# A change to a kernel

A Trainium2 kernel in Tile for eight cores. Each change is traced through the code before it is run; then its result is given, and at the end why.

## The inputs

From the reference program:

~~~python
kernel_name = 'mk_decoder_preln_d1_seqx_r4_e6a87b'
~~~

The reference program's inputs, by name, type and shape, before any split over the cores:

~~~text
x: bfloat16 [4, 512, 512]
ctx_2048: bfloat16 [4, 512, 512]
L0_attn_Wk: bfloat16 [512, 512]
L0_attn_Wv: bfloat16 [512, 512]
L0_attn_Wr: bfloat16 [512, 512]
L0_attn_Wo: bfloat16 [512, 512]
L0_attn_tm_k: bfloat16 [1, 1, 512]
L0_attn_tm_v: bfloat16 [1, 1, 512]
L0_attn_tm_r: bfloat16 [1, 1, 512]
L0_attn_time_decay: bfloat16 [512]
L0_attn_time_first: bfloat16 [512]
L0_attn_ln_g: bfloat16 [512]
L0_attn_ln_b: bfloat16 [512]
L0_xattn_w: bfloat16 [512]
L0_xattn_u: bfloat16 [512]
L0_ffn_gate_w: bfloat16 [1408, 512]
L0_ffn_up_w: bfloat16 [1408, 512]
L0_ffn_down_w: bfloat16 [512, 1408]
L0_ffn_gate_s: bfloat16 [1408]
L0_ffn_up_s: bfloat16 [1408]
L0_ffn_down_s: bfloat16 [512]
~~~

## The kernel

This version passes the check below. Parts that the changes do not touch are left out, as marked.

~~~python
import numpy as np
from concourse import mybir
import concourse.bass as bass
from concourse import masks
A = mybir.AluOpType
F = mybir.ActivationFunctionType
F32 = mybir.dt.float32
BF = mybir.dt.bfloat16
GROUPS = [list(range(8))]
P, C, T, NJ, H = 128, 4, 256, 11, 128
IS, IH, HS = 176, 88, 64
EPS = 1e-5
BIG = 1.0e38
SHIFT = 20.0
def input_shard_spec():
    tok = (("core_a", "core_b"), "hbm", None)
    every = ("core_a", "core_b", "hbm")
    return {"x": tok, "ctx_2048": tok, "L0_ffn_gate_w": (every, None), "L0_ffn_up_w": (every, None),
            "L0_ffn_down_w": (every, None), "L0_ffn_gate_s": (every,), "L0_ffn_up_s": (every,),
            "L0_ffn_down_s": (every,)}
def kernel(tc, ins, outs):
    nc = tc.nc
    ve, sc, gp, pe, sp = nc.vector, nc.scalar, nc.gpsimd, nc.tensor, nc.sync
# ... lines 24 to 30 left out
    iota = nc.inline_tensor(np.tile(np.concatenate([np.arange(T), np.arange(H - 1, -1, -1)]).astype(np.float32), (P, 1)), name="step_table")
    with tc.sbuf_pool(name="sb", bufs=1) as sb, \
            tc.psum_pool(name="bk", bufs=5) as bkp, tc.psum_pool(name="tp", bufs=2) as tpp, tc.psum_pool(name="jk", bufs=1) as jkp, \
            tc.manual_schedule():
        shared = {"y2": "kb", "rd2": "rd", "e1": "d1", "e1v": "d2", "x2": "s1", "z3": "kbu",
                  "k2": "PL", "xc3": "xc1", "sq3": "sq1", "hdn": "nWk", "sg": "nWv", "ev": "xx", "dgc": "nWr", "rowmax": "mn", "junk2": "rl", "G": "xmWr", "wv2": "nWk", "lnd": "nWo",
                  "or10": "tWk", "or11": "tWv"}
        def bank(shape=(P, C, H), dt=F32):
            return bkp.tile(list(shape), dt, name="bk", tag="bk")
        def tp(shape, dt):
            return tpp.tile(list(shape), dt, name="tp", tag="tp")
        def st(shape, dt, name, tag=None):
            return sb.tile(list(shape), dt, name=name, tag=tag or shared.get(name, name))
        hsl = [slice(0, H), slice(H, T)]
        jkw = st([P, 512], BF, "jkw")
        jk = jkp.tile([P, 512], F32, name="jk")
        gp.memset(jkw[:], 0.0)
        def keep_warm(n):
            for _ in range(n):
                pe.matmul(jk[:], jkw[:, 0:P], jkw[:], start=True, stop=True)
        def exchange(dst, src):
            with tc.collective(replica_groups=GROUPS, shared_outs=[dst[:]], sems=1) as cc:
                n = cc.remote_dma_broadcast_einops(dst[:], src, remote_sem=cc.sems[0], repeat="R p f -> S p R f")
                cc.wait_inc(cc.sems[0], n, acquire=[dst[:]])
        xt = st([P, 2, 512], BF, "xt")
        xv = ins["x"][0].rearrange("(a p) d -> a p d", p=P)
        wn = {n: st([P, C, 512], BF, "n" + n) for n in ("Wk", "Wv", "Wr", "Wo")}
        def wload(n):
            sp.dma_start(out=wn[n][:], in_=ins["L0_attn_" + n].rearrange("(m p) d -> p m d", p=P))
# ... lines 60 to 65 left out
        def pload(eng, i):
            eng.dma_start(out=pr2[4 * i:4 * i + 4, :], in_=ins[names[i]].rearrange("(c p) -> c p", p=P))
# ... lines 68 to 70 left out
        ct = st([P, 2, 512], BF, "ct")
        gsn = st([IH, 2, 512], BF, "gsn")
        usn = st([IH, 2, 512], BF, "usn")
        dsn = st([HS, NJ * P], BF, "dsn")
        sp.dma_start(out=xt[:, 0, :], in_=xv[0])
        sc.dma_start(out=xt[:, 1, :], in_=xv[1])
# ... lines 77 to 84 left out
        sc.dma_start(out=par[:], in_=table[bass.ds(pid_a, 1), :, :].rearrange("a p f -> (a p) f"))
        sp.dma_start(out=steps[:], in_=iota[:, :])
        slot = (ve.partition_id() // 2) * 2
        ident = st([P, P], BF, "ident")
        ones = st([P, P], BF, "ones")
        eps = st([P, 1], F32, "eps")
        nhalf = st([P, 1], F32, "nhalf")
# ... lines 92 to 99 left out
        warm = st([P, 1], F32, "warm")
        sc.activation(warm[:], zero[:], F.Exp)
        bst = st([P, 2, 6], F32, "bst")
        mv = st([P, 2, 2], F32, "mv")
        v0 = st([P, 2], F32, "v0")
        rs0 = st([P, 2], F32, "rs0")
        xn = st([P, 2, 512], BF, "xn")
        tm = st([P, 12], F32, "tm")
        tmi = st([P, 2 * C], F32, "tmi")
        keep_warm(8)
        tp1 = bank([P, 12], BF)
        pe.transpose(tp1[:], pr1[:], ident[0:12, 0:12])
        sc.copy(tm[:], tp1[:])
        for a in range(2):
            ve.bn_stats(bst[:, a, :], xt[:, a, :])
            ve.bn_aggr(mv[:, a, :], bst[:, a, :])
            ve.tensor_scalar(v0[:, a:a + 1], mv[:, a, 1:2], EPS, None, A.add)
            gp.tensor_tensor(rs0[:, a:a + 1], v0[:, a:a + 1], nhalf[:], A.pow)
        nmu = st([P, 2], F32, "nmu")
        for a in range(2):
            ve.tensor_scalar(xn[:, a, :], xt[:, a, :], mv[:, a, 0:1], rs0[:, a:a + 1], A.subtract, A.mult)
            if a == 0:
                ve.tensor_scalar(tmi[:], tm[:, 0:2 * C], -1.0, 1.0, A.mult, A.add)
                ve.tensor_scalar(nmu[:], mv[:, :, 0], -1.0, None, A.mult)
        ptx = [bank([P, C, H], BF), bank([P, C, H], BF)]
        def xtrans(a):
            for c in range(C):
                pe.transpose(ptx[a][:, c, :], xn[:, a, c * P:(c + 1) * P], ident[:])
        wt = {n: st([P, C, 512], BF, "t" + n) for n in ("Wk", "Wv", "Wr", "Wo")}
        def wtrans(n, h):
            pt = tp([P, 2, 512], BF)
            for q in range(2):
                c = 2 * h + q
                for m in range(C):
                    pe.transpose(pt[:, q, m * P:(m + 1) * P], wn[n][:, m, c * P:(c + 1) * P], ident[:])
            return pt
        def wevac(n, h, pt, copy):
            copy(wt[n][:, 2 * h:2 * h + 2, :], pt[:])
        xx = st([P, C, T], BF, "xx")
        xs = st([P, C, T], BF, "xs")
        hs = st([P, C], BF, "hs")
        hr = st([P, 8, C], BF, "hr")
        diff = st([P, C, T], BF, "diff")
        xtrans(0)
        ve.tensor_copy(xx[:, :, hsl[0]], ptx[0][:])
        ve.tensor_copy(xs[:, :, 1:H + 1], ptx[0][:])
        xtrans(1)
        ve.tensor_copy(hs[:], ptx[1][:, :, H - 1])
        ve.tensor_copy(xx[:, :, hsl[1]], ptx[1][:])
        ve.tensor_copy(xs[:, :, H + 1:T], ptx[1][:, :, 0:H - 1])
        exchange(hr, hs[:])
        gp.memset(wn["Wr"][0:1, 0, 0:2], 0.0)
        gp.memset(wn["Wo"][0:1, 0, 0:2], 0.0)
        gp.memset(gsn[0:1, 0, 0:2], 0.0)
        gp.memset(ct[0:1, 0, 0:2], 0.0)
        wload("Wr")
        wload("Wo")
        sp.dma_start(out=gsn[:], in_=ins["L0_ffn_gate_w"].rearrange("(a p) d -> p a d", p=IH))
        sp.dma_start(out=usn[:], in_=ins["L0_ffn_up_w"].rearrange("(a p) d -> p a d", p=IH))
        sp.dma_start(out=dsn[:], in_=ins["L0_ffn_down_w"][:, :])
        sp.dma_start(out=ct[:], in_=ins["ctx_2048"][0].rearrange("(a p) d -> p a d", p=P))
        wk2 = st([P, C, 512], BF, "wk2")
        wv2 = st([P, C, 512], BF, "wv2")
        pq = st([P, 20], F32, "pq")
        fs = st([P, 5], F32, "fs")
        tp2 = bank([P, 25], BF)
        pe.transpose(tp2[:, 0:20], pr2[:], ident[0:20, 0:20])
        pe.transpose(tp2[0:IH, 20:24], pr3[:], ident[0:4, 0:4])
        pe.transpose(tp2[0:HS, 24:25], pr4[:], ident[0:1, 0:1])
        def ctrans(n, c, new):
            pt = new([P, 512], BF)
            for m in range(C):
                pe.transpose(pt[:, m * P:(m + 1) * P], wn[n][:, m, c * P:(c + 1) * P], ident[:])
            return pt
        def ve_scale(dst, c, pt, sk, o):
            ve.tensor_scalar(dst[:, c, :], pt[:], sk[:, o + c:o + c + 1], None, A.mult)
        def sc_scale(dst, c, pt, sk, o):
            sc.mul(dst[:, c, :], pt[:], sk[:, o + c:o + c + 1])
        kps = [bank([P, 2, T]), bank([P, 2, T])]
        def kmm(ps, w, rhs, c, first, last, ms=range(C)):
            for m in ms:
                pe.matmul(ps[m // 2][:, m % 2, :], w[:, c, m * P:(m + 1) * P], rhs[:, c, :], start=first and m % 2 == 0, stop=last and m % 2 == 1)
# ... lines 182 to 189 left out
        sc_scale(wk, 3, pk[3], tm, 0)
        ve_scale(wk2, 0, pk[0], tmi, 0)
        sc_scale(wk2, 2, pk[2], tmi, 0)
        ve_scale(wk2, 1, pk[1], tmi, 0)
        ve_scale(wk2, 3, pk[3], tmi, 0)
        ve.tensor_scalar(xs[:, :, 0], hr[:, bass.ds(slot, 1), :].rearrange("p a f -> p (a f)"), par[:, 0:1], None, A.mult)
        for c in order:
            kmm(kps, wk, xx, c, c == 0, False)
        pw = {0: ctrans("Wv", 0, tp), 1: ctrans("Wv", 1, tp)}
        sc.copy(pq[:], tp2[:, 0:20])
        sc.copy(fs[0:IH, 0:4], tp2[0:IH, 20:24])
        sc.copy(fs[0:HS, 4:5], tp2[0:HS, 24:25])
        wv = wt["Wv"]
        ve_scale(wv, 0, pw[0], tm, 4)
        ve_scale(wv2, 0, pw[0], tmi, 4)
        sc_scale(wv, 1, pw[1], tm, 4)
        def prms(n, k=C):
            return pq[:, col[n]:col[n] + k]
        kb = st([P, C, T], BF, "kb")
        for m2 in range(2):
            for i, c in enumerate((0, 1, 3, 2)):
                kmm(kps, wk2, xs, c, False, i == 3, (2 * m2, 2 * m2 + 1))
        xm = {"Wr": st([P, C, T], BF, "xmWr")}
        gp.tensor_tensor(diff[:], xx[:], xs[:], A.subtract)
        hgb = st([P, 2 * C], F32, "hgb")
        uu = st([P, 2, C], F32, "uu")
        ew = st([P, C], F32, "ew")
        eu = st([P, C], F32, "eu")
        G = st([P, C, T], BF, "G")
        Gr = st([P, C, H], BF, "Gr")
        g128 = st([P, C], F32, "g128")
        def wcol(c):
            return pq[:, col["xattn_w"] + c:col["xattn_w"] + c + 1]
        vps = [bank([P, 2, T]), bank([P, 2, T])]
        kmm(vps, wv, xx, 0, True, False)
        sc.copy(kb[:, 0:2, :], kps[0][:])
        sc_scale(wv2, 1, pw[1], tmi, 4)
        sc.copy(kb[:, 2:4, :], kps[1][:])
        kmm(vps, wv2, xs, 0, False, False)
        kmm(vps, wv, xx, 1, False, False)
        kmm(vps, wv2, xs, 1, False, False)
        pw[2] = ctrans("Wv", 2, tp)
        pw[3] = ctrans("Wv", 3, tp)
        ve_scale(wv, 2, pw[2], tm, 4)
        ve_scale(wv2, 2, pw[2], tmi, 4)
        sc_scale(wv, 3, pw[3], tm, 4)
        sc_scale(wv2, 3, pw[3], tmi, 4)
        for c in (2, 3):
            kmm(vps, wv, xx, c, False, False)
            kmm(vps, wv2, xs, c, False, c == 3)
        wr = [wtrans("Wr", 0), wtrans("Wr", 1)]
        dgf = st([IH, 4, IH], BF, "dgf")
        gp.tensor_tensor(dgf[:], ident[0:IH, 0:IH].unsqueeze(1).to_broadcast([IH, 4, IH]),
                         fs[0:IH, 0:4].unsqueeze(2).to_broadcast([IH, 4, IH]), A.mult)
        for c in range(C):
            gp.tensor_scalar(xm["Wr"][:, c, :], diff[:, c, :], tm[:, 8 + c:9 + c], 0.0, A.mult, A.add)
        def proj(n):
            ps = [bank([P, 2, T]), bank([P, 2, T])]
            for m in range(C):
                for c in range(C):
                    pe.matmul(ps[m // 2][:, m % 2, :], wt[n][:, c, m * P:(m + 1) * P], xm[n][:, c, :], start=c == 0, stop=c == C - 1)
            return ps
        PL = st([P, C, T], BF, "PL")
        for c in range(C):
            ve.tensor_tensor_scan(PL[:, c, :], zero[:, 0:1].to_broadcast([P, T]), kb[:, c, :], -BIG, A.add, A.max)
        mE = st([P, C], F32, "mE")
        mR = st([P, 8, C], F32, "mR")
        nmE = st([P, C], F32, "nmE")
        ve.tensor_copy(mE[:], PL[:, :, T - 1])
        ve.tensor_scalar(nmE[:], PL[:, :, T - 1], -1.0, None, A.mult)
        exchange(mR, mE[:])
        gp.tensor_tensor(xm["Wr"][:], xm["Wr"][:], xs[:], A.add)
        kbu = st([P, C, T], BF, "kbu")
        gp.tensor_tensor(kbu[:], kb[:], prms("attn_time_first").unsqueeze(2).to_broadcast([P, C, T]), A.add)
        vb = st([P, C, T], BF, "vb")
        ve.tensor_scalar(uu[:, 0, :], prms("xattn_u"), -60.0, 85.0, A.max, A.min)
        ve.tensor_scalar(hgb[:], pq[:, col["attn_ln_g"]:col["attn_ln_g"] + 2 * C], 0.5, None, A.mult)
        ve.tensor_scalar(uu[:, 1, :], uu[:, 0, :], 0.0, 0.5, A.max, A.mult)
        wevac("Wr", 0, wr[0], ve.tensor_copy)
        ve.tensor_scalar(uu[:, 1, :], uu[:, 1, :], -SHIFT, None, A.add)
        wsum = st([P, C], F32, "wsum")
        wmean = st([P, C], F32, "wmean")
        woc = st([P, C, 512], BF, "woc")
        def wo_unit(h):
            pt = wtrans("Wo", h)
            for q in range(2):
                c = 2 * h + q
                sc.activation(wt["Wo"][:, c, :], pt[:, q, :], F.Copy, accum_out=wsum[:, c:c + 1])
        f2l = st([P, C, T], BF, "f2l")
        cE = st([P, 2, C], F32, "cE")
        cR = st([P, 8, 2 * C], F32, "cR")
        junk = st([P, C, T], BF, "junk", "xmWk")
        for c in range(C):
            sc.activation(f2l[:, c, :], kb[:, c, :], F.Exp, bias=nmE[:, c:c + 1], accum_out=cE[:, 1, c:c + 1])
        for m2 in range(2):
            sc.copy(vb[:, 2 * m2:2 * m2 + 2, :], vps[m2][:])
        wevac("Wr", 1, wr[1], sc.copy)
        dgd = st([HS, HS], BF, "dgd")
        gp.tensor_tensor(dgd[:], ident[0:HS, 0:HS], fs[0:HS, 4:5].to_broadcast([HS, HS]), A.mult)
        gl, ul, dl = st([P, C, IS], BF, "gl"), st([P, C, IS], BF, "ul"), st([P, NJ, HS], BF, "dl")
        def share(src, dst, o):
            for h in range(2):
                pt = tp([P, 2, IS], F32)
                for q in range(2):
                    c = 2 * h + q
                    for a in range(2):
                        pe.matmul(pt[:, q, a * IH:(a + 1) * IH], src[:, a, c * P:(c + 1) * P], dgf[:, o + a, :], start=True, stop=True)
                sc.copy(dst[:, 2 * h:2 * h + 2, :], pt[:])
        def share_down():
            for j0, j1 in ((0, 8), (8, NJ)):
                pt = tp([P, j1 - j0, HS], F32)
                for j in range(j0, j1):
                    pe.matmul(pt[:, j - j0, :], dsn[:, j * P:(j + 1) * P], dgd[:], start=True, stop=True)
                sc.copy(dl[:, j0:j1, :], pt[:])
        def share_g():
            share(gsn, gl, 0)
            share(usn, ul, 2)
        rps = proj("Wr")
        mc = st([P, C], F32, "mc")
        ve.tensor_scalar(mc[:], mR[:, bass.ds(slot, 1), :].rearrange("p a f -> p (a f)"), par[:, 0:1], par[:, 2:3], A.mult, A.add)
        PP = st([P, C, T], BF, "PP")
        PS1 = st([P, C, T], BF, "PS1")
        for c in range(C):
            ve.tensor_scalar(PP[:, c, :], PL[:, c, :], mc[:, c:c + 1], None, A.max)
        ve.tensor_copy(PS1[:, :, 0], mc[:])
        d2 = st([P, C, T], BF, "d2")
        ve.tensor_tensor(d2[:], kb[:], PP[:], A.subtract)
        ve.tensor_copy(PS1[:, :, 1:T], PP[:, :, 0:T - 1])
        f2 = st([P, C, T], BF, "f2")
        sc.activation(f2[:], d2[:], F.Exp)
        d1 = st([P, C, T], BF, "d1")
        ve.tensor_tensor(d1[:], PS1[:], PP[:], A.subtract)
        f1 = st([P, C, T], BF, "f1")
        sc.activation(f1[:], d1[:], F.Exp)
        share_g()
        s1 = st([P, C, T], BF, "s1")
        for c in range(C):
            ve.tensor_tensor_reduce(out=junk[:, c, :], in0=f2l[:, c, :], in1=vb[:, c, :], scale=1.0, scalar=0.0,
                                    op0=A.mult, op1=A.add, accum_out=cE[:, 0, c:c + 1])
        exchange(cR, cE[:].rearrange("p a c -> p (a c)"))
        ve.tensor_tensor(s1[:], kbu[:], PS1[:], A.subtract)
        f2v = st([P, C, T], BF, "f2v")
        rl = st([P, C, T], BF, "rl")
        mn = st([P, C, T], BF, "mn")
        ve.tensor_tensor(f2v[:], f2[:], vb[:], A.mult)
        ve.tensor_scalar(mn[:], s1[:], 0.0, None, A.min)
        ve.tensor_scalar(rl[:], s1[:], 0.0, None, A.max)
        th = st([P, C, T], BF, "th")
        eb = st([P, C, T], BF, "eb")
        ea = st([P, C, T], BF, "ea")
        sc.activation(eb[:], mn[:], F.Exp)
        sc.activation(ea[:], rl[:], F.Exp, scale=-1.0)
        for m2 in range(2):
            sc.activation(th[:, 2 * m2:2 * m2 + 2, :], rps[m2][:], F.Tanh, scale=0.5)
        sc.preload_act_table_set("natural_log_exp_and_others")
        ev = st([P, C, T], BF, "ev")
        gT, uT, dT = st([P, C, 8, IS], BF, "gT"), st([P, C, 8, IS], BF, "uT"), st([P, 8, NJ, HS], BF, "dT")
        xcen = st([P, 2, 512], BF, "xcen")
        def gather(dst, src):
            with tc.collective(replica_groups=GROUPS, shared_outs=[dst[:]], sems=1) as cc:
                inc = sum(cc.remote_dma_broadcast_einops(dst[:, c, :, :], src[:, c, :], remote_sem=cc.sems[0], repeat="R p i -> S p R i")
                          for c in range(C))
                cc.wait_inc(cc.sems[0], inc, acquire=[dst[:]])
        gather(gT, gl)
        sc.activation(eu[:], uu[:, 0, :], F.Exp)
        deu = st([P, C, P], BF, "deu")
        gp.tensor_tensor(deu[:], ident[:].unsqueeze(1).to_broadcast([P, C, P]), eu[:].unsqueeze(2).to_broadcast([P, C, P]), A.mult)
        for a in range(2):
            gp.tensor_scalar(xcen[:, a, :], xt[:, a, :], 1.0, nmu[:, a:a + 1], A.mult, A.add)
        for h in range(2):
            gp.tensor_tensor(ev[:, :, hsl[h]], eb[:, :, hsl[h]], vb[:, :, hsl[h]], A.mult)
        ab0 = st([P, 2 * C], F32, "ab0")
        cs = cR[:, bass.ds(slot, 1), :].rearrange("p a f -> p (a f)")
        AA = st([P, C, T + 2], BF, "AA")
        BB = st([P, C, T + 2], BF, "BB")
        ve.tensor_scalar(ab0[:], cs, par[:, 0:1], None, A.mult)
        ve.tensor_scalar(ab0[:, C:], ab0[:, C:], par[:, 1:2], None, A.add)
        ve.tensor_copy(AA[:, :, 0], ab0[:, 0:C])
        ve.tensor_copy(BB[:, :, 0], ab0[:, C:])
        def scan1(S, val, o, h):
            for c in range(C):
                init = ab0[:, o + c:o + c + 1] if h == 0 else S[:, c, H:H + 1]
                ve.tensor_tensor_scan(S[:, c, 1 + h * H:1 + h * H + H], f1[:, c, hsl[h]], val[:, c, hsl[h]], init, A.mult, A.add)
        gr = st([P, C, T], BF, "gr")
        br = st([P, C, T], BF, "br")
        gp.tensor_scalar(br[:, 0, :], th[:, 0, :], hgb[:, C:C + 1], hgb[:, C:C + 1], A.mult, A.add)
        for c in range(1, C):
            gp.tensor_scalar(br[:, c, :], th[:, c, :], hgb[:, C + c:C + c + 1], hgb[:, C + c:C + c + 1], A.mult, A.add)
        gather(uT, ul)
        for c in range(C):
            gp.tensor_scalar(gr[:, c, :], th[:, c, :], hgb[:, c:c + 1], hgb[:, c:c + 1], A.mult, A.add)
        def center_wo():
            gp.tensor_scalar(wmean[:], wsum[:], -1.0 / 512.0, 0.0, A.mult, A.add)
            for c in range(C):
                gp.tensor_scalar(woc[:, c, :], wt["Wo"][:, c, :], 1.0, wmean[:, c:c + 1], A.mult, A.add)
        y = st([P, C, T], BF, "y")
        den = st([P, C, T], BF, "den")
        num = st([P, C, T], BF, "num")
        lnd = st([P, C, T], F32, "lnd")
        rd = st([P, C, T], BF, "rd")
        pden, pnum = [None] * 2, [None] * 2
        def den1(h):
            ve.tensor_tensor(den[:, :, hsl[h]], ea[:, :, hsl[h]], BB[:, :, hsl[h]], A.mult)
            pden[h] = bank()
            for c in range(C):
                pe.matmul(pden[h][:, c, :], ident[:], eb[:, c, hsl[h]], start=True, stop=False)
                pe.matmul(pden[h][:, c, :], ident[:], den[:, c, hsl[h]], start=False, stop=True)
            sc.activation(lnd[:, :, hsl[h]], pden[h][:], F.Ln)
            sc.activation(rd[:, :, hsl[h]], lnd[:, :, hsl[h]], F.Exp, scale=-1.0)
        def num1(h):
            ve.tensor_tensor(num[:, :, hsl[h]], ea[:, :, hsl[h]], AA[:, :, hsl[h]], A.mult)
            pnum[h] = bank()
            for c in range(C):
                pe.matmul(pnum[h][:, c, :], ident[:], ev[:, c, hsl[h]], start=True, stop=False)
                pe.matmul(pnum[h][:, c, :], ident[:], num[:, c, hsl[h]], start=False, stop=True)
        def y1(h):
            ve.tensor_tensor(y[:, :, hsl[h]], pnum[h][:], rd[:, :, hsl[h]], A.mult)
        class Norm:
            def __init__(self, src, name):
                self.src = src
                self.xc = st([P, C, T], BF, "xc" + name)
                self.sq = st([P, C, T], BF, "sq" + name)
                self.lv = st([P, T], F32, "lv" + name)
                self.rs = st([P, 1, T], BF, "rs" + name)
                self.ps = [None, None]
            def mean(self, h):
                self.ps[h] = bank([P, 2, H])
                for c in range(C):
                    pe.matmul(self.ps[h][:, 0, :], ones[:], self.src[:, c, hsl[h]], start=c == 0, stop=c == C - 1)
            def center(self, h):
                s = hsl[h]
                ve.tensor_tensor(self.xc[:, :, s], self.src[:, :, s], self.ps[h][:, 0:1, :].to_broadcast([P, C, H]), A.subtract)
            def var(self, h):
                s = hsl[h]
                ve.tensor_tensor(self.sq[:, :, s], self.xc[:, :, s], self.xc[:, :, s], A.mult)
                if self.ps[h] is None:
                    self.ps[h] = bank([P, 2, H])
                for c in range(C):
                    pe.matmul(self.ps[h][:, 1, :], ones[:], self.sq[:, c, s], start=c == 0, stop=c == C - 1)
                sc.activation(self.lv[:, s], self.ps[h][:, 1, :], F.Ln, bias=eps[:])
                sc.activation(self.rs[:, 0, s], self.lv[:, s], F.Exp, scale=-0.5)
            def var_pool(self, h):
                s = hsl[h]
                ve.tensor_tensor(self.sq[:, :, s], self.xc[:, :, s], self.xc[:, :, s], A.mult)
                for c in range(C):
                    pe.matmul(self.ps[h][:, 1, :], ones[:], self.sq[:, c, s], start=c == 0, stop=c == C - 1)
                ve.tensor_scalar(self.lv[:, s], self.ps[h][:, 1, :], EPS, None, A.add)
                gp.tensor_tensor(self.rs[:, 0, s], self.lv[:, s], nhalf[:].to_broadcast([P, H]), A.pow)
            def rsb(self, h):
                return self.rs[:, :, hsl[h]].to_broadcast([P, C, H])
        n1 = Norm(y, "1")
        n2 = Norm(None, "2")
        rw = st([P, C, T], BF, "rw")
        x1 = st([P, C, T], BF, "x1")
        x1p, x1c = [None, None], [None, None]
        def x1start(h, lst, w, xr, ps):
            lst[h] = ps
            for m in range(C):
                pe.matmul(lst[h][:, m, :], xr[:, h, m * P:(m + 1) * P], ident[:], start=m == 0, stop=False)
                for c in range(C):
                    pe.matmul(lst[h][:, m, :], w[:, c, m * P:(m + 1) * P], br[:, c, hsl[h]], start=False, stop=False)
        def x1end(h, lst, w):
            for m in range(C):
                for c in range(C):
                    pe.matmul(lst[h][:, m, :], w[:, c, m * P:(m + 1) * P], rw[:, c, hsl[h]], start=False, stop=m == C - 1 and c == C - 1)
        def gain(h):
            ve.tensor_tensor(rw[:, :, hsl[h]], n1.xc[:, :, hsl[h]], gr[:, :, hsl[h]], A.mult)
        def rw1(h):
            s = hsl[h]
            ve.tensor_tensor(rw[:, :, s], rw[:, :, s], n1.rsb(h), A.mult)
            x1end(h, x1c, woc)
            sc.copy(n2.xc[:, :, s], x1c[h][:])
        k2 = st([P, C, T], BF, "k2")
        def kk(h):
            ve.tensor_tensor(k2[:, :, hsl[h]], n2.xc[:, :, hsl[h]], n2.rsb(h), A.mult)
        v2 = st([P, C, T], BF, "v2")
        def exchange_dt():
            with tc.collective(replica_groups=GROUPS, shared_outs=[dT[:]], sems=1) as cc:
                n = cc.remote_dma_broadcast_einops(dT[:].rearrange("p r j i -> p r (j i)"), dl[:].rearrange("p j i -> p (j i)"),
                                                   remote_sem=cc.sems[0], repeat="R p i -> S p R i")
                cc.wait_inc(cc.sems[0], n, acquire=[dT[:]])
        scan1(BB, f2, C, 0)
        den1(0)
        wo_unit(0)
        wo_unit(1)
        share_down()
        center_wo()
        exchange_dt()
        scan1(AA, f2v, 0, 0)
        num1(0)
        scan1(BB, f2, C, 1)
        y1(0)
        n1.mean(0)
        den1(1)
        scan1(AA, f2v, 0, 1)
        n1.center(0)
        num1(1)
        n1.var(0)
        gain(0)
        x1start(0, x1c, woc, xcen, bank())
        y1(1)
        n1.mean(1)
        ptc = tp([P, C, T], BF)
        for a in range(2):
            for c in range(C):
                pe.transpose(ptc[:, c, a * P:(a + 1) * P], ct[:, a, c * P:(c + 1) * P], ident[:])
        sc.copy(v2[:], ptc[:])
        sc.activation(ew[:], prms("xattn_w"), F.Exp)
        rw1(0)
        n1.center(1)
        n1.var(1)
        x1start(1, x1c, woc, xcen, bank())
        gain(1)
        n2.var(0)
        rw1(1)
        kk(0)
        m2E = st([P, 2, C], F32, "m2E")
        m2x = st([P, C], F32, "m2x")
        m2R = st([P, 8, C], F32, "m2R")
        b1 = st([P, 2, C], F32, "b1")
        e1 = st([P, C, T], BF, "e1")
        e1v = st([P, C, T], BF, "e1v")
        PQ = [[st([P, C, H + 2], BF, "PQ%d%d" % (i, h)) for h in range(2)] for i in range(2)]
        for i in range(2):
            gp.memset(PQ[i][0][:, :, 0:1], 0.0)
        rowmax = st([P, C, H], BF, "rowmax")
        def kmax(h, dst):
            ve.tensor_tensor(rowmax[:, :, 0:64], k2[:, :, h * H:h * H + 64], k2[:, :, h * H + 64:h * H + H], A.max)
            ve.tensor_tensor(rowmax[:, :, 64:96], rowmax[:, :, 0:32], rowmax[:, :, 32:64], A.max)
            ve.tensor_reduce(dst, rowmax[:, :, 64:96], mybir.AxisListType.X, A.max)
        def bias2(h):
            ve.scalar_tensor_tensor(b1[:, h, :], m2E[:, h, :], -1.0, uu[:, 1, :], A.mult, A.subtract)
        def e2(h):
            for c in range(C):
                sc.activation(e1[:, c, hsl[h]], k2[:, c, hsl[h]], F.Exp, bias=b1[:, h, c:c + 1])
        def ev2(h):
            ve.tensor_tensor(e1v[:, :, hsl[h]], e1[:, :, hsl[h]], v2[:, :, hsl[h]], A.mult)
        def scan2(i, h):
            E = (e1v, e1)[i]
            for c in range(C):
                init = 0.0 if h == 0 else PQi[:, i, c:c + 1]
                ve.tensor_tensor_scan(PQ[i][h][:, c, 1:H + 1], ew[:, c:c + 1].to_broadcast([P, H]), E[:, c, hsl[h]], init, A.mult, A.add)
# ... lines 532 to 537 left out
        def pe2(i, h):
            n2p[i][h] = bank()
            for c in range(C):
                pe.matmul(n2p[i][h][:, c, :], deu[:, c, :], (e1v, e1)[i][:, c, hsl[h]], start=c == 0, stop=False)
                pe.matmul(n2p[i][h][:, c, :], ident[:], PQ[i][h][:, c, 0:H], start=False, stop=False)
        kmax(0, m2E[:, 0, :])
        bias2(0)
        e2(0)
        n2.var(1)
        sc.activation(g128[:], prms("xattn_w"), F.Exp, scale=float(H))
        for h in range(2):
            x1start(h, x1p, wt["Wo"], xt, tp([P, C, H], F32))
            x1end(h, x1p, wt["Wo"])
        scan2(1, 0)
        ev2(0)
        kk(1)
# ... lines 554 to 558 left out
        dmab = st([P, C], F32, "dmab")
        ve.tensor_tensor(dmab[:], m2E[:, 0, :], m2E[:, 1, :], A.subtract)
        sc.activation(fab[:], dmab[:], F.Exp)
        for c in range(C):
            sc.activation(Gr[:, c, :], rsteps, F.Exp, scale=wcol(c))
        for h in range(2):
            sc.copy(x1[:, :, hsl[h]], x1p[h][:])
        scan2(0, 0)
        pe2(1, 0)
        pe2(0, 0)
        for i in range(2):
            ve.tensor_tensor(PQi[:, i, :], PQ[i][0][:, :, H], fab[:], A.mult)
        ev2(1)
        junk2 = st([P, C, H], BF, "junk2")
        for i in range(2):
            for c in range(C):
# ... lines 575 to 591 left out
        def carry(h):
            for i in range(2):
                ve.scalar_tensor_tensor(pqc[:, h, i, :], pq2R[:, bass.ds(slot, 1), i * C:(i + 1) * C].rearrange("p a f -> p (a f)"),
                                        par[:, 0:1], fac[:, h, :], A.mult, A.mult)
        dgc = st([P, 2, 2, C, P], BF, "dgc")
        x2 = st([P, C, T], BF, "x2")
        y2 = st([P, C, T], BF, "y2")
        lnd2 = st([P, C, T], F32, "lnd2", "lnd")
        rd2 = st([P, C, T], BF, "rd2")
        def fix_den(h):
            for c in range(C):
                sc.mul(dgc[:, h, 1, c, :], ident[:], pqc[:, h, 1, c:c + 1])
                pe.matmul(n2p[1][h][:, c, :], dgc[:, h, 1, c, :], G[:, c, hsl[h]], start=False, stop=c == C - 1)
            sc.activation(lnd2[:, :, hsl[h]], n2p[1][h][:], F.Ln)
            sc.activation(rd2[:, :, hsl[h]], lnd2[:, :, hsl[h]], F.Exp, scale=-1.0)
        def fix_num(h):
            for c in range(C):
                ve.tensor_scalar(dgc[:, h, 0, c, :], ident[:], pqc[:, h, 0, c:c + 1], None, A.mult)
                pe.matmul(n2p[0][h][:, c, :], dgc[:, h, 0, c, :], G[:, c, hsl[h]], start=False, stop=c == C - 1)
        n3 = Norm(x2, "3")
        z3 = st([P, C, T], BF, "z3")
        def yy(h):
            s = hsl[h]
            ve.tensor_tensor(y2[:, :, s], n2p[0][h][:], rd2[:, :, s], A.mult)
        def xx2(h):
            s = hsl[h]
            ve.tensor_tensor(x2[:, :, s], y2[:, :, s], x1[:, :, s], A.add)
            n3.mean(h)
        def zz(h):
            ve.tensor_tensor(z3[:, :, hsl[h]], n3.xc[:, :, hsl[h]], n3.rsb(h), A.mult)
        keep_warm(6)
        carry(0)
        fix_den(0)
        fix_num(0)
# ... lines 626 to 639 left out
        hdn = st([P, NJ, T], BF, "hdn")
        sg = st([P, NJ, T], BF, "sg")
        groups = ((0, 4), (4, 8), (8, NJ))
        def gateup(a, g):
            s = hsl[a]
            j0, j1 = groups[g]
            k = j1 - j0
            bks = []
            held[a, g] = bks
            for w in (gT, uT):
                bkt = bank()
                for j in range(j0, j1):
                    for c in range(C):
                        pe.matmul(bkt[:, j - j0, :], w[:, c, :, :].rearrange("p r i -> p (r i)")[:, j * P:(j + 1) * P], z3[:, c, s], start=c == 0, stop=c == C - 1)
                bks.append(bkt)
        def act(a, g):
            s = hsl[a]
            j0, j1 = groups[g]
            k = j1 - j0
            bks = held[a, g]
            sc.activation(sg[:, j0:j1, s], bks[0][:, 0:k, :], F.Silu)
            ve.tensor_tensor(hdn[:, j0:j1, s], bks[1][:, 0:k, :], sg[:, j0:j1, s], A.mult)
        held = {}
        def down(a, cut):
            s = hsl[a]
            w = 512 // cut
            outc = [st([P, 8, w], BF, "or%d%d" % (a, b)) for b in range(cut)]
            with tc.collective(replica_groups=GROUPS, shared_outs=[o[:] for o in outc], sems=cut) as cc:
                inc = []
                for b in range(cut):
                    op = tp([P, w], F32)
                    for c in range(b * C // cut, (b + 1) * C // cut):
                        pe.matmul(op[:, c * P - b * w:(c + 1) * P - b * w], x2[:, c, s], ident[:], start=c == b * C // cut, stop=False)
                    for j in range(NJ):
                        pe.matmul(op[:], hdn[:, j, s], dT[:, b * 8 // cut:(b + 1) * 8 // cut, j, :], start=False, stop=j == NJ - 1)
                    ob = st([P, w], BF, "ob%d%d" % (a, b))
                    ve.tensor_copy(ob[:], op[:])
                    inc.append(cc.remote_dma_broadcast_einops(outc[b][:], ob[:], remote_sem=cc.sems[b], repeat="R p f -> S p R f"))
                for b in range(cut):
                    cc.wait_inc(cc.sems[b], inc[b], acquire=[outc[b][:]])
            dst = outs[0][:, :, :].flatten().rearrange("(r a p b d) -> a b p r d", r=8, a=2, p=P, b=cut)
            for b in range(cut):
                sp.dma_start(out=dst[a, b], in_=outc[b][:])
        gateup(0, 0)
        yy(1)
        xx2(1)
        act(0, 0)
        n3.center(1)
        gateup(0, 1)
        n3.var_pool(1)
        act(0, 1)
        gateup(0, 2)
        zz(1)
        act(0, 2)
        down(0, 1)
        for g in range(3):
            gateup(1, g)
            act(1, g)
        down(1, 2)
~~~

## The check

Each version is built for the chip and then run in the instruction-level simulator with its race detector on. The run must end, and the outputs must be finite and agree with the reference within bounds. A version can fail by a data race, a semaphore race, a deadlock, NaN or inf, wrong values, a read of memory that it has not written, or a refusal by the build. The simulator fills memory that was never written with NaN and refuses most reads of bytes that still belong to an earlier tile. Tile gives a tile its slot at its first write; tiles of one tag take their slots in the order in which the code first writes them, while other ready work may be reordered; a deadlock over slots is found when the kernel is built. The race detector takes semaphore waits and drains, with what follows from them, as order. Queue order serves between TensorE's matmuls and transposes, except in the row-tile case below; on another engine it does not order a compute instruction's write after an earlier compute instruction's read, whatever the distance. It also counts as data races, when nothing orders them, two engines on one PSUM bank and 32-partition quadrant, reads included; two matmuls from different row tiles of one tiling mode into one bank and quadrant; and two Pool instructions in which different Q7 cores both read or both write the same 16 partitions, the cores being counted from each operand's start partition. A wait on an engine's compute instruction covers its earlier compute instructions. Most reads of SBUF or PSUM bytes last written under another tensor's name are refused, padding included.

## Change 1, to the kernel above

~~~diff
--- before.py
+++ after.py
@@ -33,7 +33,7 @@
             tc.psum_pool(name="bk", bufs=5) as bkp, tc.psum_pool(name="tp", bufs=2) as tpp, tc.psum_pool(name="jk", bufs=1) as jkp, \
             tc.manual_schedule():
         shared = {"y2": "kb", "rd2": "rd", "e1": "d1", "e1v": "d2", "x2": "s1", "z3": "kbu",
-                  "k2": "PL", "xc3": "xc1", "sq3": "sq1", "hdn": "nWk", "sg": "nWv", "ev": "xx", "dgc": "nWr", "rowmax": "mn", "junk2": "rl", "G": "xmWr", "wv2": "nWk", "lnd": "nWo",
+                  "k2": "PL", "xc3": "xc1", "sq3": "sq1", "hdn": "nWk", "sg": "nWv", "ev": "xx", "dgc": "nWr", "rowmax": "mn", "junk2": "rl", "G": "m0Wv", "lnd": "tWk",
                   "or10": "tWk", "or11": "tWv"}
         def bank(shape=(P, C, H), dt=F32):
             return bkp.tile(list(shape), dt, name="bk", tag="bk")
@@ -105,7 +105,7 @@
         rs0 = st([P, 2], F32, "rs0")
         xn = st([P, 2, 512], BF, "xn")
         tm = st([P, 12], F32, "tm")
-        tmi = st([P, 2 * C], F32, "tmi")
+        tmi = st([P, 3 * C], F32, "tmi")
         keep_warm(8)
         tp1 = bank([P, 12], BF)
         pe.transpose(tp1[:], pr1[:], ident[0:12, 0:12])
@@ -119,8 +119,12 @@
         for a in range(2):
             ve.tensor_scalar(xn[:, a, :], xt[:, a, :], mv[:, a, 0:1], rs0[:, a:a + 1], A.subtract, A.mult)
             if a == 0:
-                ve.tensor_scalar(tmi[:], tm[:, 0:2 * C], -1.0, 1.0, A.mult, A.add)
+                ve.tensor_scalar(tmi[:], tm[:], -1.0, 1.0, A.mult, A.add)
                 ve.tensor_scalar(nmu[:], mv[:, :, 0], -1.0, None, A.mult)
+        xcen = st([P, 2, 512], BF, "xcen")
+        def xcenter(a):
+            gp.tensor_scalar(xcen[:, a, :], xt[:, a, :], 1.0, nmu[:, a:a + 1], A.mult, A.add)
+        xcenter(0)
         ptx = [bank([P, C, H], BF), bank([P, C, H], BF)]
         def xtrans(a):
             for c in range(C):
@@ -139,7 +143,11 @@
         xs = st([P, C, T], BF, "xs")
         hs = st([P, C], BF, "hs")
         hr = st([P, 8, C], BF, "hr")
-        diff = st([P, C, T], BF, "diff")
+        xm = {n: [st([P, C, T], BF, "m%d%s" % (i, n)) for i in range(2)] for n in ("Wv", "Wr")}
+        def mix(n, i, o):
+            src, scale = ((xx, tm), (xs, tmi))[i]
+            for c in range(C):
+                gp.tensor_scalar(xm[n][i][:, c, :], src[:, c, :], scale[:, o + c:o + c + 1], 0.0, A.mult, A.add)
         xtrans(0)
         ve.tensor_copy(xx[:, :, hsl[0]], ptx[0][:])
         ve.tensor_copy(xs[:, :, 1:H + 1], ptx[0][:])
@@ -157,9 +165,10 @@
         sp.dma_start(out=gsn[:], in_=ins["L0_ffn_gate_w"].rearrange("(a p) d -> p a d", p=IH))
         sp.dma_start(out=usn[:], in_=ins["L0_ffn_up_w"].rearrange("(a p) d -> p a d", p=IH))
         sp.dma_start(out=dsn[:], in_=ins["L0_ffn_down_w"][:, :])
+        xcenter(1)
+        mix("Wv", 0, 4)
         sp.dma_start(out=ct[:], in_=ins["ctx_2048"][0].rearrange("(a p) d -> p a d", p=P))
         wk2 = st([P, C, 512], BF, "wk2")
-        wv2 = st([P, C, 512], BF, "wv2")
         pq = st([P, 20], F32, "pq")
         fs = st([P, 5], F32, "fs")
         tp2 = bank([P, 25], BF)
@@ -195,22 +204,20 @@
         ve.tensor_scalar(xs[:, :, 0], hr[:, bass.ds(slot, 1), :].rearrange("p a f -> p (a f)"), par[:, 0:1], None, A.mult)
         for c in order:
             kmm(kps, wk, xx, c, c == 0, False)
-        pw = {0: ctrans("Wv", 0, tp), 1: ctrans("Wv", 1, tp)}
+        mix("Wv", 1, 4)
+        mix("Wr", 0, 8)
+        wv = [wtrans("Wv", 0), wtrans("Wv", 1)]
         sc.copy(pq[:], tp2[:, 0:20])
         sc.copy(fs[0:IH, 0:4], tp2[0:IH, 20:24])
         sc.copy(fs[0:HS, 4:5], tp2[0:HS, 24:25])
-        wv = wt["Wv"]
-        ve_scale(wv, 0, pw[0], tm, 4)
-        ve_scale(wv2, 0, pw[0], tmi, 4)
-        sc_scale(wv, 1, pw[1], tm, 4)
+        wevac("Wv", 0, wv[0], ve.tensor_copy)
+        wevac("Wv", 1, wv[1], sc.copy)
         def prms(n, k=C):
             return pq[:, col[n]:col[n] + k]
         kb = st([P, C, T], BF, "kb")
         for m2 in range(2):
             for i, c in enumerate((0, 1, 3, 2)):
                 kmm(kps, wk2, xs, c, False, i == 3, (2 * m2, 2 * m2 + 1))
-        xm = {"Wr": st([P, C, T], BF, "xmWr")}
-        gp.tensor_tensor(diff[:], xx[:], xs[:], A.subtract)
         hgb = st([P, 2 * C], F32, "hgb")
         uu = st([P, 2, C], F32, "uu")
         ew = st([P, C], F32, "ew")
@@ -220,35 +227,23 @@
         g128 = st([P, C], F32, "g128")
         def wcol(c):
             return pq[:, col["xattn_w"] + c:col["xattn_w"] + c + 1]
-        vps = [bank([P, 2, T]), bank([P, 2, T])]
-        kmm(vps, wv, xx, 0, True, False)
+        sc.activation(ew[:], prms("xattn_w"), F.Exp)
         sc.copy(kb[:, 0:2, :], kps[0][:])
-        sc_scale(wv2, 1, pw[1], tmi, 4)
         sc.copy(kb[:, 2:4, :], kps[1][:])
-        kmm(vps, wv2, xs, 0, False, False)
-        kmm(vps, wv, xx, 1, False, False)
-        kmm(vps, wv2, xs, 1, False, False)
-        pw[2] = ctrans("Wv", 2, tp)
-        pw[3] = ctrans("Wv", 3, tp)
-        ve_scale(wv, 2, pw[2], tm, 4)
-        ve_scale(wv2, 2, pw[2], tmi, 4)
-        sc_scale(wv, 3, pw[3], tm, 4)
-        sc_scale(wv2, 3, pw[3], tmi, 4)
-        for c in (2, 3):
-            kmm(vps, wv, xx, c, False, False)
-            kmm(vps, wv2, xs, c, False, c == 3)
         wr = [wtrans("Wr", 0), wtrans("Wr", 1)]
+        wevac("Wr", 0, wr[0], sc.copy)
+        wevac("Wr", 1, wr[1], sc.copy)
         dgf = st([IH, 4, IH], BF, "dgf")
         gp.tensor_tensor(dgf[:], ident[0:IH, 0:IH].unsqueeze(1).to_broadcast([IH, 4, IH]),
                          fs[0:IH, 0:4].unsqueeze(2).to_broadcast([IH, 4, IH]), A.mult)
-        for c in range(C):
-            gp.tensor_scalar(xm["Wr"][:, c, :], diff[:, c, :], tm[:, 8 + c:9 + c], 0.0, A.mult, A.add)
         def proj(n):
             ps = [bank([P, 2, T]), bank([P, 2, T])]
-            for m in range(C):
+            for i in range(2):
                 for c in range(C):
-                    pe.matmul(ps[m // 2][:, m % 2, :], wt[n][:, c, m * P:(m + 1) * P], xm[n][:, c, :], start=c == 0, stop=c == C - 1)
+                    kmm(ps, wt[n], xm[n][i], c, i == 0 and c == 0, i == 1 and c == C - 1)
             return ps
+        vps = proj("Wv")
+        rps = proj("Wr")
         PL = st([P, C, T], BF, "PL")
         for c in range(C):
             ve.tensor_tensor_scan(PL[:, c, :], zero[:, 0:1].to_broadcast([P, T]), kb[:, c, :], -BIG, A.add, A.max)
@@ -258,23 +253,29 @@
         ve.tensor_copy(mE[:], PL[:, :, T - 1])
         ve.tensor_scalar(nmE[:], PL[:, :, T - 1], -1.0, None, A.mult)
         exchange(mR, mE[:])
-        gp.tensor_tensor(xm["Wr"][:], xm["Wr"][:], xs[:], A.add)
+        mix("Wr", 1, 8)
         kbu = st([P, C, T], BF, "kbu")
         gp.tensor_tensor(kbu[:], kb[:], prms("attn_time_first").unsqueeze(2).to_broadcast([P, C, T]), A.add)
         vb = st([P, C, T], BF, "vb")
         ve.tensor_scalar(uu[:, 0, :], prms("xattn_u"), -60.0, 85.0, A.max, A.min)
         ve.tensor_scalar(hgb[:], pq[:, col["attn_ln_g"]:col["attn_ln_g"] + 2 * C], 0.5, None, A.mult)
         ve.tensor_scalar(uu[:, 1, :], uu[:, 0, :], 0.0, 0.5, A.max, A.mult)
-        wevac("Wr", 0, wr[0], ve.tensor_copy)
         ve.tensor_scalar(uu[:, 1, :], uu[:, 1, :], -SHIFT, None, A.add)
-        wsum = st([P, C], F32, "wsum")
         wmean = st([P, C], F32, "wmean")
+        wmeanb = st([P, C], BF, "wmeanb")
         woc = st([P, C, 512], BF, "woc")
+        def wo_mean():
+            pm = bank([P, C])
+            for c in range(C):
+                for m in range(C):
+                    pe.matmul(pm[:, c:c + 1], wn["Wo"][:, m, c * P:(c + 1) * P], ones[:, 0:1], start=c == 0 and m == 0, stop=c == C - 1 and m == C - 1)
+            sc.mul(wmean[:], pm[:], -1.0)
+            sc.copy(wmeanb[:], pm[:])
         def wo_unit(h):
             pt = wtrans("Wo", h)
             for q in range(2):
                 c = 2 * h + q
-                sc.activation(wt["Wo"][:, c, :], pt[:, q, :], F.Copy, accum_out=wsum[:, c:c + 1])
+                sc.activation(woc[:, c, :], pt[:, q, :], F.Identity, bias=wmean[:, c:c + 1])
         f2l = st([P, C, T], BF, "f2l")
         cE = st([P, 2, C], F32, "cE")
         cR = st([P, 8, 2 * C], F32, "cR")
@@ -283,9 +284,7 @@
             sc.activation(f2l[:, c, :], kb[:, c, :], F.Exp, bias=nmE[:, c:c + 1], accum_out=cE[:, 1, c:c + 1])
         for m2 in range(2):
             sc.copy(vb[:, 2 * m2:2 * m2 + 2, :], vps[m2][:])
-        wevac("Wr", 1, wr[1], sc.copy)
         dgd = st([HS, HS], BF, "dgd")
-        gp.tensor_tensor(dgd[:], ident[0:HS, 0:HS], fs[0:HS, 4:5].to_broadcast([HS, HS]), A.mult)
         gl, ul, dl = st([P, C, IS], BF, "gl"), st([P, C, IS], BF, "ul"), st([P, NJ, HS], BF, "dl")
         def share(src, dst, o):
             for h in range(2):
@@ -304,7 +303,7 @@
         def share_g():
             share(gsn, gl, 0)
             share(usn, ul, 2)
-        rps = proj("Wr")
+        wo_mean()
         mc = st([P, C], F32, "mc")
         ve.tensor_scalar(mc[:], mR[:, bass.ds(slot, 1), :].rearrange("p a f -> p (a f)"), par[:, 0:1], par[:, 2:3], A.mult, A.add)
         PP = st([P, C, T], BF, "PP")
@@ -321,7 +320,6 @@
         ve.tensor_tensor(d1[:], PS1[:], PP[:], A.subtract)
         f1 = st([P, C, T], BF, "f1")
         sc.activation(f1[:], d1[:], F.Exp)
-        share_g()
         s1 = st([P, C, T], BF, "s1")
         for c in range(C):
             ve.tensor_tensor_reduce(out=junk[:, c, :], in0=f2l[:, c, :], in1=vb[:, c, :], scale=1.0, scalar=0.0,
@@ -337,26 +335,21 @@
         th = st([P, C, T], BF, "th")
         eb = st([P, C, T], BF, "eb")
         ea = st([P, C, T], BF, "ea")
+        for m2 in range(2):
+            sc.activation(th[:, 2 * m2:2 * m2 + 2, :], rps[m2][:], F.Tanh, scale=0.5)
         sc.activation(eb[:], mn[:], F.Exp)
         sc.activation(ea[:], rl[:], F.Exp, scale=-1.0)
-        for m2 in range(2):
-            sc.activation(th[:, 2 * m2:2 * m2 + 2, :], rps[m2][:], F.Tanh, scale=0.5)
         sc.preload_act_table_set("natural_log_exp_and_others")
         ev = st([P, C, T], BF, "ev")
         gT, uT, dT = st([P, C, 8, IS], BF, "gT"), st([P, C, 8, IS], BF, "uT"), st([P, 8, NJ, HS], BF, "dT")
-        xcen = st([P, 2, 512], BF, "xcen")
         def gather(dst, src):
             with tc.collective(replica_groups=GROUPS, shared_outs=[dst[:]], sems=1) as cc:
                 inc = sum(cc.remote_dma_broadcast_einops(dst[:, c, :, :], src[:, c, :], remote_sem=cc.sems[0], repeat="R p i -> S p R i")
                           for c in range(C))
                 cc.wait_inc(cc.sems[0], inc, acquire=[dst[:]])
-        gather(gT, gl)
         sc.activation(eu[:], uu[:, 0, :], F.Exp)
         deu = st([P, C, P], BF, "deu")
-        gp.tensor_tensor(deu[:], ident[:].unsqueeze(1).to_broadcast([P, C, P]), eu[:].unsqueeze(2).to_broadcast([P, C, P]), A.mult)
-        for a in range(2):
-            gp.tensor_scalar(xcen[:, a, :], xt[:, a, :], 1.0, nmu[:, a:a + 1], A.mult, A.add)
-        for h in range(2):
+        def evh(h):
             gp.tensor_tensor(ev[:, :, hsl[h]], eb[:, :, hsl[h]], vb[:, :, hsl[h]], A.mult)
         ab0 = st([P, 2 * C], F32, "ab0")
         cs = cR[:, bass.ds(slot, 1), :].rearrange("p a f -> p (a f)")
@@ -372,16 +365,11 @@
                 ve.tensor_tensor_scan(S[:, c, 1 + h * H:1 + h * H + H], f1[:, c, hsl[h]], val[:, c, hsl[h]], init, A.mult, A.add)
         gr = st([P, C, T], BF, "gr")
         br = st([P, C, T], BF, "br")
-        gp.tensor_scalar(br[:, 0, :], th[:, 0, :], hgb[:, C:C + 1], hgb[:, C:C + 1], A.mult, A.add)
-        for c in range(1, C):
-            gp.tensor_scalar(br[:, c, :], th[:, c, :], hgb[:, C + c:C + c + 1], hgb[:, C + c:C + c + 1], A.mult, A.add)
-        gather(uT, ul)
-        for c in range(C):
-            gp.tensor_scalar(gr[:, c, :], th[:, c, :], hgb[:, c:c + 1], hgb[:, c:c + 1], A.mult, A.add)
-        def center_wo():
-            gp.tensor_scalar(wmean[:], wsum[:], -1.0 / 512.0, 0.0, A.mult, A.add)
-            for c in range(C):
-                gp.tensor_scalar(woc[:, c, :], wt["Wo"][:, c, :], 1.0, wmean[:, c:c + 1], A.mult, A.add)
+        def gains():
+            for c in range(C):
+                gp.tensor_scalar(br[:, c, :], th[:, c, :], hgb[:, C + c:C + c + 1], hgb[:, C + c:C + c + 1], A.mult, A.add)
+            for c in range(C):
+                gp.tensor_scalar(gr[:, c, :], th[:, c, :], hgb[:, c:c + 1], hgb[:, c:c + 1], A.mult, A.add)
         y = st([P, C, T], BF, "y")
         den = st([P, C, T], BF, "den")
         num = st([P, C, T], BF, "num")
@@ -428,20 +416,12 @@
                     pe.matmul(self.ps[h][:, 1, :], ones[:], self.sq[:, c, s], start=c == 0, stop=c == C - 1)
                 sc.activation(self.lv[:, s], self.ps[h][:, 1, :], F.Ln, bias=eps[:])
                 sc.activation(self.rs[:, 0, s], self.lv[:, s], F.Exp, scale=-0.5)
-            def var_pool(self, h):
-                s = hsl[h]
-                ve.tensor_tensor(self.sq[:, :, s], self.xc[:, :, s], self.xc[:, :, s], A.mult)
-                for c in range(C):
-                    pe.matmul(self.ps[h][:, 1, :], ones[:], self.sq[:, c, s], start=c == 0, stop=c == C - 1)
-                ve.tensor_scalar(self.lv[:, s], self.ps[h][:, 1, :], EPS, None, A.add)
-                gp.tensor_tensor(self.rs[:, 0, s], self.lv[:, s], nhalf[:].to_broadcast([P, H]), A.pow)
             def rsb(self, h):
                 return self.rs[:, :, hsl[h]].to_broadcast([P, C, H])
         n1 = Norm(y, "1")
         n2 = Norm(None, "2")
         rw = st([P, C, T], BF, "rw")
-        x1 = st([P, C, T], BF, "x1")
-        x1p, x1c = [None, None], [None, None]
+        x1c = [None, None]
         def x1start(h, lst, w, xr, ps):
             lst[h] = ps
             for m in range(C):
@@ -468,15 +448,22 @@
                 n = cc.remote_dma_broadcast_einops(dT[:].rearrange("p r j i -> p r (j i)"), dl[:].rearrange("p j i -> p (j i)"),
                                                    remote_sem=cc.sems[0], repeat="R p i -> S p R i")
                 cc.wait_inc(cc.sems[0], n, acquire=[dT[:]])
+        mu1 = st([P, 2], F32, "mu1")
+        def mu(h):
+            pm = bank([P, 1])
+            for i, t in enumerate((br, rw)):
+                for c in range(C):
+                    pe.matmul(pm[:], t[:, c, hsl[h]], wmeanb[:, c:c + 1], start=i == 0 and c == 0, stop=i == 1 and c == C - 1)
+            ve.tensor_tensor(mu1[:, h:h + 1], pm[:], nmu[:, h:h + 1], A.subtract)
+        evh(0)
+        evh(1)
+        gains()
         scan1(BB, f2, C, 0)
         den1(0)
+        scan1(AA, f2v, 0, 0)
+        num1(0)
         wo_unit(0)
         wo_unit(1)
-        share_down()
-        center_wo()
-        exchange_dt()
-        scan1(AA, f2v, 0, 0)
-        num1(0)
         scan1(BB, f2, C, 1)
         y1(0)
         n1.mean(0)
@@ -489,20 +476,25 @@
         x1start(0, x1c, woc, xcen, bank())
         y1(1)
         n1.mean(1)
-        ptc = tp([P, C, T], BF)
-        for a in range(2):
-            for c in range(C):
-                pe.transpose(ptc[:, c, a * P:(a + 1) * P], ct[:, a, c * P:(c + 1) * P], ident[:])
-        sc.copy(v2[:], ptc[:])
-        sc.activation(ew[:], prms("xattn_w"), F.Exp)
+        share(gsn, gl, 0)
+        gather(gT, gl)
         rw1(0)
         n1.center(1)
         n1.var(1)
+        share(usn, ul, 2)
+        gather(uT, ul)
         x1start(1, x1c, woc, xcen, bank())
         gain(1)
         n2.var(0)
+        ptc = tp([P, C, T], BF)
+        for a in range(2):
+            for c in range(C):
+                pe.transpose(ptc[:, c, a * P:(a + 1) * P], ct[:, a, c * P:(c + 1) * P], ident[:])
+        sc.copy(v2[:], ptc[:])
         rw1(1)
         kk(0)
+        gp.tensor_tensor(deu[:], ident[:].unsqueeze(1).to_broadcast([P, C, P]), eu[:].unsqueeze(2).to_broadcast([P, C, P]), A.mult)
+        gp.tensor_tensor(dgd[:], ident[0:HS, 0:HS], fs[0:HS, 4:5].to_broadcast([HS, HS]), A.mult)
         m2E = st([P, 2, C], F32, "m2E")
         m2x = st([P, C], F32, "m2x")
         m2R = st([P, 8, C], F32, "m2R")
@@ -546,8 +538,8 @@
         n2.var(1)
         sc.activation(g128[:], prms("xattn_w"), F.Exp, scale=float(H))
         for h in range(2):
-            x1start(h, x1p, wt["Wo"], xt, tp([P, C, H], F32))
-            x1end(h, x1p, wt["Wo"])
+            mu(h)
+        share_down()
         scan2(1, 0)
         ev2(0)
         kk(1)
@@ -561,8 +553,6 @@
         sc.activation(fab[:], dmab[:], F.Exp)
         for c in range(C):
             sc.activation(Gr[:, c, :], rsteps, F.Exp, scale=wcol(c))
-        for h in range(2):
-            sc.copy(x1[:, :, hsl[h]], x1p[h][:])
         scan2(0, 0)
         pe2(1, 0)
         pe2(0, 0)
@@ -615,10 +605,11 @@
             ve.tensor_tensor(y2[:, :, s], n2p[0][h][:], rd2[:, :, s], A.mult)
         def xx2(h):
             s = hsl[h]
-            ve.tensor_tensor(x2[:, :, s], y2[:, :, s], x1[:, :, s], A.add)
+            ve.tensor_tensor(x2[:, :, s], y2[:, :, s], n2.xc[:, :, s], A.add)
             n3.mean(h)
         def zz(h):
             ve.tensor_tensor(z3[:, :, hsl[h]], n3.xc[:, :, hsl[h]], n3.rsb(h), A.mult)
+        exchange_dt()
         keep_warm(6)
         carry(0)
         fix_den(0)
@@ -673,7 +664,7 @@
                     for j in range(NJ):
                         pe.matmul(op[:], hdn[:, j, s], dT[:, b * 8 // cut:(b + 1) * 8 // cut, j, :], start=False, stop=j == NJ - 1)
                     ob = st([P, w], BF, "ob%d%d" % (a, b))
-                    ve.tensor_copy(ob[:], op[:])
+                    ve.tensor_scalar(ob[:], op[:], mu1[:, a:a + 1], None, A.add)
                     inc.append(cc.remote_dma_broadcast_einops(outc[b][:], ob[:], remote_sem=cc.sems[b], repeat="R p f -> S p R f"))
                 for b in range(cut):
                     cc.wait_inc(cc.sems[b], inc[b], acquire=[outc[b][:]])
@@ -683,13 +674,13 @@
         gateup(0, 0)
         yy(1)
         xx2(1)
-        act(0, 0)
         n3.center(1)
         gateup(0, 1)
-        n3.var_pool(1)
-        act(0, 1)
+        n3.var(1)
+        act(0, 0)
         gateup(0, 2)
         zz(1)
+        act(0, 1)
         act(0, 2)
         down(0, 1)
         for g in range(3):
~~~

### Trace

1. The hunks, in order.
- Tag map: `G` goes to `m0Wv`, `lnd` to `tWk`, `wv2` goes away.
- `tmi` grows from 8 to 12 columns and takes `1 - tm` over all of `tm`.
- `xcen` is made early, on Pool, by `xcenter(a)`.
- `diff` becomes four tiles `m0Wv`, `m1Wv`, `m0Wr`, `m1Wr`, filled by `mix(n, i, o)`.
- `mix("Wv", 0, 4)` goes after the loads; `mix("Wv", 1, 4)` and `mix("Wr", 0, 8)` go after the `wk` matmuls.
- The Wv path becomes `wtrans`/`wevac` and `proj("Wv")`; `proj` sums over `i` in 0, 1; `rps = proj("Wr")` moves up to follow it.
- `mix("Wr", 1, 8)` replaces the add after `exchange(mR, mE[:])`.
- `wo_mean` gives `wmean` and `wmeanb`; `wo_unit` writes `woc` directly.
- `share_g`'s work, the gathers, `ptc`, `share_down`, `exchange_dt`, `deu` and `dgd` move later; Tanh moves up.
- `x1` and `x1p` go; `mu(h)` fills `mu1`, added in `down`.
- `var_pool` goes; the tail reorders `act`.

2. Tag `tWk`. The tiles are `wt["Wk"]` (4*512*2 = 4096 bytes), `lnd` (4*256*4 = 4096) and `or10` (8*256*2 = 4096). Is `wt["Wk"]` finished before `lnd`? `kmm(kps, wk, xx, ...)` stands before `den1(0)`, which writes `lnd`. The binding of `wk` is in left-out lines. `or10` is first written in `down(1, 2)`, after the last `lnd` read in `den1(1)`. The sharing is ordered.

3. Tag `m0Wv`. The first tile is written by `mix("Wv", 0, 4)`; `G` is declared later and its write is in left-out lines. The printed readers of `m0Wv` end in `proj("Wv")`. No printed line contradicts the order. Net growth is about 8192 - 6144 = 2 KiB, and the full total cannot be formed.

4. `tmi` at offset 8. `mix("Wr", 1, 8)` reads `tmi[:, 8..11]`. The write is `ve.tensor_scalar(tmi[:], tm[:], -1.0, 1.0, ...)` with 12 columns on both sides, and `tm` is filled by `sc.copy(tm[:], tp1[:])`. `xcenter(0)` reads `nmu`, written at `a == 0` for both columns from `mv`, whose two halves come from the previous loop. These are covered.

5. The new mix tiles, by writer and reader. The writer is `gp.tensor_scalar(xm[n][i][:, c, :], src[:, c, :], scale[...], ...)`. By the time the program reaches `vps = proj("Wv")` the calls made are:
- `("Wv", 0)`, from `xx` and `tm`.
- `("Wv", 1)`, from `xs` and `tmi`, after the write of `xs[:, :, 0]` from `hr`.
- `("Wr", 0)`, from `xx` and `tm`.
All operands are SBUF and legal for Pool.

6. `proj("Wv")`, run by hand. At i = 0, c = 0, `kmm(ps, wt["Wv"], xm["Wv"][0], 0, True, False)` starts at m = 0 and m = 2, one start per bank. By the PSUM page of the Trainium skill a starting matmul clears the written bits of the whole bank, so m = 1 and m = 3 find clear bits and overwrite. A middle trip, i = 1, c = 0, adds `m1Wv`. At i = 1, c = 3 the stop comes at odd m. Both tiles are written and both halves of `wt["Wv"]` were evacuated by `wevac`.

7. `proj("Wr")`, run by hand on the next line. At i = 0, c = 0..3 the moving operand is `m0Wr`, written in step 5. At i = 1, c = 0 it is `rhs[:, c, :]` with `rhs = xm["Wr"][1]`, tile `m1Wr`. Who has written `m1Wr`? The only call with `("Wr", 1)` is `mix("Wr", 1, 8)`, and it stands after the `PL` scans and `exchange(mR, mE[:])`, below `rps = proj("Wr")`. No other printed line names `xm["Wr"][1]`, and its name `m1Wr` shares no tag with an earlier writer.

8. Could scheduling bring the write forward? Dependencies are taken from program order through each tile's access history, so a write emitted after a read is made to follow that read. The matmuls at i = 1 therefore read the tile before its first write, 16 of them (c = 0..3, m = 0..3). Its slot is also only given at the first write, so at the read the tile has no data under its name. In the old code the add on `xm["Wr"]` stood before the later `rps = proj("Wr")`; the move upward of `proj` left the second mix behind. This is a read of unwritten memory on every schedule. If the builder resolves the slot before the read, the bytes are NaN or foreign; if it refuses, the cause is the same.

9. Banks around there. `vps` and `rps` take four of five `bk` slots and `wo_mean` the fifth; the `kps` banks are released by the `kb` copies before them. `wr` in `tp` follows the two `wevac("Wv", ...)` calls. No slot cycle shows.

10. `wo_mean` and `wo_unit`. `wn["Wo"]` keeps its own tag now that `lnd` has left it. `sc.mul(wmean[:], pm[:], -1.0)` precedes the `bias=wmean` reads. The scale of `ones` is in left-out lines, though `Norm.mean` uses it as an average over 512. The bias is an SBUF column. Arithmetic agrees.

11. `mu(h)`. `lhsT` is `t[:, c, hsl[h]]` and `rhs` is `wmeanb[:, c:c + 1]`, so `pm` has tokens on partitions. `pm` minus `nmu` restores the token mean, which `down` adds per partition. `n2.xc` in place of `x1` differs only by that mean, which `n3` removes. One PSUM input on VectorE is legal.

12. The tail. `gateup(0, 0)` holds two banks, `n3.ps[1]` one, `gateup(0, 1)` two: five, once `yy(1)` has freed its bank. `act(0, 0)` stands before `gateup(0, 2)`, so two return. `share_down` follows the `dgd` write. These places hold, subject to the left-out lines.

13. Weighing. The one certain fault is step 7: `proj("Wr")` consumes `m1Wr` ahead of its only writer, whatever the timing. A stall in the build over the missing slot, or NaN spreading, are other faces of it, ranked lower. The forecast is a refused read of memory never written.

Verdict before the run: it reads memory that it has not written, or goes out of bounds (chance of passing: 3 in 100).

### Result

The version read memory that it had not written, or went out of bounds.

~~~text
concourse.bass_interp.WorkerFailure: Worker process crashed during simulation: 1 (exit code 1), 2 (exit code 1), 3 (exit code 1), 4 (exit code 1), 5 (exit code 1), 6 (exit code 1), 7 (exit code 1), 8 (exit code 1)
Worker 1 raised RuntimeError: Attempt to read data for sbuf tensor m1Wr_208 (id: 47) accessed memory that's uninitialized
(The other workers' errors are in this exception's `raised`, and on stderr.)
~~~

## Trying a fix

Step 7 found it. All eight workers stop; worker 1 names `m1Wr_208`, the tile `xm["Wr"][1]`, which `rps = proj("Wr")` reads above its only writer, `mix("Wr", 1, 8)`. Putting the projection just below that mix supplies the data and keeps every engine's own order.

~~~diff
--- before.py
+++ after.py
@@ -244,5 +244,4 @@
             return ps
         vps = proj("Wv")
-        rps = proj("Wr")
         PL = st([P, C, T], BF, "PL")
         for c in range(C):
@@ -255,4 +254,5 @@
         exchange(mR, mE[:])
         mix("Wr", 1, 8)
+        rps = proj("Wr")
         kbu = st([P, C, T], BF, "kbu")
         gp.tensor_tensor(kbu[:], kb[:], prms("attn_time_first").unsqueeze(2).to_broadcast([P, C, T]), A.add)
~~~

The 16 matmuls that read `m1Wr` now follow its write and wait for it. No TensorE instruction and no bank tile stands between the old and new places, so bank order stays two `vps`, two `rps`, then the one of `wo_mean`, and SBUF use is unchanged. The remaining risk is a later fault that the early stop hid: the left-out lines, the tags of `G` and `lnd`, the moved gathers, or the bf16 mean in `mu`. A pass is more likely than not. Chance of passing: 77 in 100.

The patched version passed the check.

The run confirms the cause: with `rps = proj("Wr")` below `mix("Wr", 1, 8)` the check passes, and no second fault showed; the patched version was not run on a chip. The patch cures the fault by making the read depend on its write. It gives up only the call's early place in the text, as no TensorE instruction lies between the two places. Moving the mix above `vps = proj("Wv")` is another place to mend, untested.

## Why change 1 failed

The deciding rule is program order, which comes from Tile: it draws dependencies from the access history, so a write emitted after a read waits for that read and cannot supply it. The simulator supplies the refusal of unwritten bytes. Before the change, `gp.tensor_tensor(xm["Wr"][:], xm["Wr"][:], xs[:], A.add)` completed the single mixed tile above the projection.

A chip would be harmed (not run): by the code, the matmuls would add whatever SBUF held there into the gate projection that Tanh reads.

The trace in hindsight. The forecast was right. Step 7 decided it by asking who writes the tile before the projection reads it, and the pass of the patched version bears that out. Step 8 left open whether the build or the read would refuse; the message shows that simulation had started. Step 3's "about 8192 - 6144 = 2 KiB" recounts as the four mix tiles against `diff`, `xmWr` and `x1`. Steps 2, 3, 10 and 12 leaned on left-out lines: the binding of `wk`, the write of `G`, the value of `ones` and part of the tail. The pass of the whole version showed no fault there, though no run tested those places alone.

To carry over. When a call is moved up, and above all one to a helper such as `proj` whose input tile has been split into parts, list every tile the call reads and find each one's write above the new call; Tile never moves a later write ahead of an earlier read.
